# A change to a kernel

A Trainium2 kernel in Tile. Each change is traced through the code before it is run; then its result is given, and at the end why.

## The inputs

From the reference program:

~~~python
kernel_name = 'mk_adaln_ffn_d2_seqx_r4_6b55d6'
~~~

The reference program's inputs, by name, type and shape:

~~~text
x: float32 [16, 256, 512]
cond_2048: float32 [16, 512]
L0_cond_rms_weight: float32 [512]
L0_cond_Wk: float32 [512, 512]
L0_cond_Wo: float32 [512, 512]
L0_cond_ln_gamma: float32 [512]
L0_cond_ln_beta: float32 [512]
L0_ffn_w1: float32 [2048, 512]
L0_ffn_w2: float32 [2048, 512]
L0_ffn_w3: float32 [512, 2048]
L1_ffn_Wr: float32 [512, 8]
L1_ffn_We: float32 [8, 512, 512]
L1_ffn_be: float32 [8, 512]
~~~

## The kernel

This version passes the check below.

~~~python
from contextlib import ExitStack
import numpy as np
import concourse.bass as bass
import concourse.tile as tile
from concourse import mybir
from concourse._compat import with_exitstack
from concourse.bass_types import dram_disjoint_views
F32 = mybir.dt.float32
BF16 = mybir.dt.bfloat16
I32 = mybir.dt.int32
U32 = mybir.dt.uint32
F8 = mybir.dt.float8e4
ET = mybir.EngineType
AF = mybir.ActivationFunctionType
ALU = mybir.AluOpType
AX = mybir.AxisListType
P = 128
MAGIC = 12582912.0
BIG = 3.0e38
TOP = 2
PH = 8
NBLK = 8
FAR = 1.0e6
LATE = PH
@with_exitstack
def adaln_ffn_kernel(ctx: ExitStack, tc: tile.TileContext, t: dict, out: bass.AP):
    nc = tc.nc
    x = t["x"]
    NB, _, _, C = x.shape
    B, NT = t["batch_of"].shape[1], NB * P * PH
    S = NT // B
    KC = C // P
    FF = t["w1T"].shape[1]
    KF = FF // P
    NF = FF // 512
    NE = t["We"].shape[0]
    RB = B // NB
    UR = P // RB
    UA = S // NBLK // PH
    AB = P // UA
    GC = P // PH
    NG = C // GC
    TAPS = t["cond"].shape[0]
    LAGS = TAPS // PH + 1
    assert UR * RB == P and S == UR * PH and AB * UA == P and TAPS % PH == 0
    x_v = x
    out_v = out[0:NT, :].rearrange("(n u p) c -> n u p c", u=P, p=PH)
    ROW = C + 3
    UPDATES = range(1, NB + 1)
    NS = TOP * NT // P + NE - 1
    RS = NT + P
    const = ctx.enter_context(tc.tile_pool(name="const", bufs=1))
    small = ctx.enter_context(tc.tile_pool(name="small", bufs=2))
    xp = ctx.enter_context(tc.tile_pool(name="xp", bufs=2))
    first_c = tc.alloc_tile_pool(name="first_c", bufs=1, side="right")
    work = tc.alloc_tile_pool(name="work", bufs=2, side="right")
    dram = ctx.enter_context(tc.tile_pool(name="dram", bufs=1, space=bass.MemoryType.DRAM))
    ps_mm = ctx.enter_context(tc.tile_pool(name="ps_mm", bufs=4, space=bass.MemoryType.PSUM))
    ps_o = ctx.enter_context(tc.tile_pool(name="ps_o", bufs=1, space=bass.MemoryType.PSUM))
    ps_t = ctx.enter_context(tc.tile_pool(name="ps_t", bufs=2, space=bass.MemoryType.PSUM))
    ps_c = ctx.enter_context(tc.tile_pool(name="ps_c", bufs=1, space=bass.MemoryType.PSUM))
    def psum(pool, shape, dtype=F32):
        return pool.tile(shape, dtype, name="acc_ps", tag="ps")
    sync = mybir.DependencyInfo(mybir.DependencyClass.Sync, mybir.DependencyReason.DATA)
    in_turn = mybir.DependencyInfo(mybir.DependencyClass.NoSync, mybir.DependencyReason.DATA)
    def given(pool, name, shape, engine):
        it = pool.tile(shape, F32, name=name)
        engine.dma_start(out=it, in_=t[name])
        return it
    ident = given(const, "ident", [P, P], nc.sync)
    ident16 = const.tile([P, P], BF16, name="ident16")
    nc.vector.tensor_copy(ident16, ident)
    ones = const.tile([P, P], F32, name="ones")
    nc.vector.memset(ones, 1.0)
    neg_half = const.tile([P, 2], F32, name="neg_half")
    nc.vector.memset(neg_half, -0.5)
    neg_magic = const.tile([P, 1], F32, name="neg_magic")
    nc.vector.memset(neg_magic, -MAGIC)
    w1q = first_c.tile([P, KC, FF], F8, name="w1q")
    w2q = first_c.tile([P, KC, FF], F8, name="w2q")
    w3q = first_c.tile([P, KF, C], F8, name="w3q")
    wm = [const.tile([P, 1], F32, name=f"wm{i}") for i in range(3)]
    gamma = first_c.tile([P, C], F32, name="gamma")
    beta = first_c.tile([P, C], F32, name="beta")
    def inv_sqrt(y, a):
        return nc.gpsimd.tensor_tensor(y, a, neg_half[: a.shape[0], : a.shape[1]], ALU.pow)
    proj_d = dram.tile([B, C], F32, name="proj_d")
    routed = nc.dram_tensor("routed", (NE * RS + P, ROW), F32, kind="Internal").ap()
    to_read, *rv = dram_disjoint_views(routed[:, :], TOP * PH * NB + NE + 2)
    rv = iter(rv)
    routings = []
    out_x1, *add_v = dram_disjoint_views(out, 1 + 2 * NS)
    add_v = iter(add_v)
    stored = []
    X = [None] * NB
    def load_x(n, engine):
        X[n] = xp.tile([P, PH, C], F32, tag="x", name="xt")
        for p in range(0, PH, 2):
            engine.dma_start(out=X[n][:, p : p + 2, :], in_=x_v[n][:, p : p + 2, :])
    cond = tc.alloc_tile_pool(name="cond", bufs=1)
    load_x(0, nc.sync)
    wk = cond.tile([P, KC, C], F32, name="wk")
    nc.sync.dma_start(out=wk, in_=t["WkT"].rearrange("(k p) f -> p k f", p=P))
    blk = given(cond, "blk", [P, t["blk"].shape[1]], nc.scalar)
    rms_c = given(cond, "rms_c", [P, KC], nc.scalar)
    query_c = given(cond, "query_c", [P, KC], nc.scalar)
    batch_of = given(cond, "batch_of", [P, B], nc.scalar)
    wo = cond.tile([P, KC, C], F32, name="wo")
    minus_half = cond.tile([1, AB * (NB - 1)], F32, name="minus_half")
    nc.gpsimd.memset(minus_half, -0.5)
    nc.gpsimd.tensor_tensor(minus_half[:, 0:1], ones[0:1, 0:1], neg_half[0:1, 0:1], ALU.pow)
    nc.gpsimd.memset(minus_half[:, 0:1], -0.5)
    big = tc.alloc_tile_pool(name="big", bufs=2)
    def order_behind(late, *early):
        for it in early:
            tc.add_manual_dep(late.ins, it.ins.name, in_turn, reason="an engine's order")
    class Weight:
        def __init__(self, i, name, wq, by_rows):
            self.i, self.wq, self.by_rows = i, wq, by_rows
            self.width = wq.shape[1] * wq.shape[2]
            self.st = big.tile(list(wq.shape), F32, tag="big", name="st")
            self.part = small.tile([P, 4], F32, tag="part", bufs=3, name="part")
            src = t[name].rearrange("(k p) f -> p k f", p=P)
            for c in range(4):
                nc.sync.dma_start(out=self.chunk(self.st, c), in_=self.chunk(src, c))
            self.acts = {}
        def chunk(self, it, c):
            if self.by_rows:
                return it[:, bass.ts(c, it.shape[1] // 4), :]
            return it[:, :, bass.ts(c, it.shape[2] // 4)]
        def sums(self, on_vector=()):
            for c in range(4):
                chunk, part = self.chunk(self.st, c), self.part[:, c : c + 1]
                if c in on_vector:
                    nc.vector.tensor_reduce(part, chunk, AX.XY, ALU.add, apply_absolute_value=True)
                else:
                    junk = work.tile([P, 4, 512], BF16, tag="hq", name="junk")
                    self.acts[c] = nc.scalar.activation(junk, chunk, AF.Abs, accum_out=part)
            tot_ps = psum(ps_t, [P, 4])
            nc.tensor.matmul(tot_ps, lhsT=ones, rhs=self.part, start=True, stop=True)
            tot = small.tile([P, 1], F32, tag="s1", bufs=3)
            nc.vector.tensor_reduce(tot, tot_ps, AX.X, ALU.add)
            nc.vector.tensor_scalar(wm[self.i], tot, 1.0 / (P * self.width), 1e-5, ALU.mult, ALU.max)
            self.scale = const.tile([P, 1], F32, name=f"wscale{self.i}")
            nc.vector.reciprocal(self.scale, wm[self.i])
        def quantise(self, c, *behind):
            s = self.chunk(self.st, c)
            d = nc.vector.tensor_scalar(s, s, self.scale, 1.0, ALU.mult, ALU.min)
            order_behind(d, *behind)
            nc.vector.tensor_scalar(s, s, -1.0, MAGIC, ALU.max, ALU.add)
            nc.scalar.activation(
                self.chunk(self.wq, c), s, AF.Identity, bias=neg_magic, saturate=False
            )
    marks, pb_ps = {}, []
    pbs = [None] * NB
    def phase_sum(engine, xs, less_urgent=False):
        it = cond.tile([P, C], F32, tag="phase_sum", bufs=NB - 1, name="phase_sum")
        for ps in (range(1, PH // 2), range(PH // 2, PH)):
            for p in ps:
                a = engine.tensor_tensor(it, xs[:, 0, :] if p == 1 else it, xs[:, p, :], ALU.add)
                if less_urgent and p == ps[0]:
                    order_behind(a, last_small[-1])
            yield it
    def attention(n0, n1, sums):
        R = (n1 - n0) * AB
        b0, nb = n0 * RB, (n1 - n0) * RB
        spans = [blk[:, AB * (NB - 2 - i) : AB * (NB - 2 - i) + R] for i in range(n1 - n0)]
        ends = [{"start": i == 0, "stop": i == n1 - n0 - 1} for i in range(n1 - n0)]
        brT_ps = psum(ps_t, [P, KC, R])
        for k in range(KC):
            for xs, mark, end in zip(sums, spans, ends):
                nc.tensor.matmul(brT_ps[:, k, :], lhsT=xs[:, bass.ts(k, P)], rhs=mark, **end)
        brT = cond.tile([P, KC, R], F32, tag="brT")
        nc.vector.tensor_copy(brT, brT_ps)
        yield
        kT_ps = psum(ps_c, [P, KC, R])
        for f in range(KC):
            for k in range(KC):
                nc.tensor.matmul(
                    kT_ps[:, f, :], lhsT=wk[:, k, bass.ts(f, P)], rhs=brT[:, k, :],
                    start=(k == 0), stop=(k == KC - 1),
                )
        sq = cond.tile([P, KC, R], F32, tag="sq")
        nc.scalar.activation(sq, kT_ps, AF.Square)
        kT = cond.tile([P, KC, R], F32, tag="kT")
        nc.vector.tensor_copy(kT, kT_ps)
        yield
        br_ps = psum(ps_o, [R, C])
        for xs, mark, end in zip(sums, spans, ends):
            nc.tensor.matmul(br_ps, lhsT=mark, rhs=xs, **end)
        br = cond.tile([R, C], F32, tag="br")
        nc.scalar.copy(br, br_ps)
        row_ps = psum(ps_t, [1, 2, R])
        for f in range(KC):
            nc.tensor.matmul(
                row_ps[:, 0, :], lhsT=ones[:, 0:1], rhs=sq[:, f, :], start=(f == 0), stop=(f == KC - 1)
            )
        for f in range(KC):
            nc.tensor.matmul(
                row_ps[:, 1, :], lhsT=wq[:, f : f + 1], rhs=kT[:, f, :], start=(f == 0), stop=(f == KC - 1)
            )
        krms = cond.tile([1, R], F32, tag="krms")
        nc.vector.tensor_scalar(krms, row_ps[:, 0, :], 1.0 / C, 1e-6, ALU.mult, ALU.add)
        nc.gpsimd.tensor_tensor(krms, krms, minus_half[:, 0:R], ALU.pow)
        yield
        rows = [1, nb, NBLK]
        row = cond.tile(rows, F32, tag="row")
        nc.vector.tensor_tensor(row.rearrange("o b n -> o (b n)"), row_ps[:, 1, :], krms, ALU.mult)
        rmax = cond.tile([1, nb, 1], F32, tag="rmax")
        nc.vector.tensor_reduce(rmax, row, AX.X, ALU.max)
        nc.vector.tensor_tensor(row, row, rmax.broadcast_to(rows), ALU.subtract)
        rexp = cond.tile(rows, F32, tag="rexp")
        marks["exp", n0] = nc.scalar.activation(rexp, row, AF.Exp)
        rsum = cond.tile([1, nb, 1], F32, tag="rsum")
        nc.vector.tensor_reduce(rsum, rexp, AX.X, ALU.add)
        nc.vector.reciprocal(rsum, rsum)
        attn = cond.tile(rows, F32, tag="attn")
        nc.vector.tensor_tensor(attn, rexp, rsum.broadcast_to(rows), ALU.mult)
        yield
        col_ps = psum(ps_t, [R, 1])
        nc.tensor.matmul(
            col_ps, lhsT=attn.rearrange("o b n -> o (b n)"), rhs=ones[0:1, 0:1], start=True, stop=True
        )
        col = small.tile([R, 1], F32, tag="s1", bufs=3)
        nc.vector.tensor_copy(col, col_ps)
        amat = cond.tile([R, nb], F32, tag="amat")
        nc.vector.tensor_scalar(amat, batch_of[:R, :nb], col, None, ALU.mult)
        att_ps = psum(ps_t, [P, KC, nb])
        for k in range(KC):
            nc.tensor.matmul(
                att_ps[:, k, :], lhsT=br[:, bass.ts(k, P)], rhs=amat, start=True, stop=True
            )
        if n0 == 0:
            each = [P, KC, UR, nb]
            att = cond.tile(each, F32, tag="att_each")
            nc.vector.tensor_copy(att, att_ps.unsqueeze(2).broadcast_to(each))
            att = att.rearrange("p k u b -> p k (u b)")
        else:
            att = cond.tile([P, KC, nb], F32, tag="att")
            nc.vector.tensor_copy(att, att_ps)
        yield
        proj_ps = psum(ps_c, [att.shape[2], C])
        for k in range(KC):
            nc.tensor.matmul(
                proj_ps, lhsT=att[:, k, :], rhs=wo[:, k, :], start=(k == 0), stop=(k == KC - 1)
            )
        if n0 == 0:
            pbs[0] = work.tile([P, C], F32, tag="pb", bufs=1, name="pb")
            marks["pb"] = nc.scalar.copy(pbs[0], proj_ps)
            pb_ps.append(proj_ps)
        else:
            proj = cond.tile([nb, C], F32, tag="proj")
            nc.vector.tensor_copy(proj, proj_ps)
            nc.sync.dma_start(out=proj_d[b0 : b0 + nb, :], in_=proj)
        yield
    last_small = []
    def quant_scale(ss, mx, width, n):
        ms = small.tile([P, n], F32, tag=f"ms{n}")
        nc.gpsimd.tensor_scalar(ms, ss, 1.0 / width, 1e-6, ALU.mult, ALU.add)
        r = small.tile([P, n], F32, tag=f"r{n}")
        last_small.append(inv_sqrt(r, ms))
        am = small.tile([P, n], F32, tag=f"am{n}")
        nc.vector.tensor_tensor(am, mx, r, ALU.mult)
        dq = small.tile([P, n], F32, tag=f"dq{n}")
        nc.vector.tensor_scalar(dq, am, 1e-5, 1.0 / 127.0, ALU.max, ALU.mult)
        iq = small.tile([P, n], F32, tag=f"iq{n}")
        nc.vector.reciprocal(iq, dq)
        sc = small.tile([P, n], F32, tag=f"sc{n}")
        nc.vector.tensor_tensor(sc, iq, r, ALU.mult)
        return sc, dq
    norm = {}
    qTs = {}
    hs, hqs, hqTs, c3s = {}, {}, {}, {}
    def layernorm(i):
        n, p0 = divmod(2 * i, PH)
        if p0 == 0 and n > 0:
            pbs[n] = work.tile([P, C], F32, tag="pb", bufs=1, name="pb")
            for r in range(RB):
                nc.sync.dma_start(
                    out=pbs[n][r:P:RB, :], in_=proj_d[n * RB + r].partition_broadcast(UR)
                )
        xt = X[n][:, p0 : p0 + 2, :]
        y = work.tile([P, 2, C], F32, tag="y", bufs=1)
        st = small.tile([P, 2, 6], F32, tag="bn")
        mv = small.tile([P, 2, 2], F32, tag="mv")
        for j in range(2):
            adder = nc.vector if i == 0 else nc.gpsimd
            adder.tensor_tensor(y[:, j, :], xt[:, j, :], pbs[n] if i else pb_ps[0], ALU.add)
            nc.vector.bn_stats(st[:, j, :], y[:, j, :])
            marks["stats", i] = nc.vector.bn_aggr(mv[:, j, :], st[:, j, :])
        ve = small.tile([P, 2], F32, tag="ve")
        nc.gpsimd.tensor_scalar(ve, mv[:, :, 1], 1e-6, 1.0, ALU.add, ALU.mult)
        rstd = small.tile([P, 2], F32, tag="rstd")
        inv_sqrt(rstd, ve)
        q = work.tile([P, 2, C], BF16, tag="q", bufs=1)
        ss = small.tile([P, 2], F32, tag="ss")
        for j in range(2):
            yj = y[:, j, :]
            nc.vector.scalar_tensor_tensor(yj, yj, mv[:, j, 0:1], gamma, ALU.subtract, ALU.mult)
            nc.vector.scalar_tensor_tensor(yj, yj, rstd[:, j : j + 1], beta, ALU.mult, ALU.add)
            nc.scalar.activation(q[:, j, :], yj, AF.Square, accum_out=ss[:, j : j + 1])
        mx = small.tile([P, 2], F32, tag="mx")
        marks["max", i] = nc.vector.tensor_reduce(mx, y, AX.X, ALU.max, apply_absolute_value=True)
        sc, dq = quant_scale(ss, mx, C, 2)
        for j in range(2):
            yj = y[:, j, :]
            nc.vector.tensor_scalar(yj, yj, sc[:, j : j + 1], MAGIC, ALU.mult, ALU.add)
        nc.scalar.activation(q, y, AF.Identity, bias=neg_magic)
        norm[i] = [q, dq]
    def turn_q(i):
        q, dq = norm[i]
        qT_ps = psum(ps_t, [P, KC, 2 * P], BF16)
        for k in range(KC):
            for j in range(2):
                nc.tensor.transpose(qT_ps[:, k, bass.ts(j, P)], q[:, j, bass.ts(k, P)], ident16)
        qTs[i] = work.tile([P, KC, 2 * P], BF16, tag="qT", name="qT")
        nc.scalar.copy(qTs[i], qT_ps)
        for w in range(2):
            c = small.tile([P, 2], F32, tag=f"c{w}", name="c")
            nc.vector.tensor_scalar(c, dq, wm[w], None, ALU.mult)
            norm[i].append(c)
    def glu(m, f):
        i, j = divmod(m, 2)
        if f == 0:
            hs[m] = work.tile([P, FF], F32, tag="h", name="h")
        c1, c2 = norm[i][2:]
        acc = []
        for wq in (w1q, w2q):
            acc.append(psum(ps_mm, [P, 512]))
            for k in range(KC):
                nc.tensor.matmul(
                    acc[-1], lhsT=qTs[i][:, k, bass.ts(j, P)], rhs=wq[:, k, bass.ts(f, 512)],
                    start=(k == 0), stop=(k == KC - 1),
                )
        h = hs[m][:, bass.ts(f, 512)]
        nc.scalar.activation(h, acc[0], AF.Silu, scale=c1[:, j : j + 1])
        nc.vector.scalar_tensor_tensor(h, acc[1], c2[:, j : j + 1], h, ALU.mult, ALU.mult)
    def quant_h(m):
        h = hs.pop(m)
        hq = hqs[m] = work.tile([P, FF], BF16, tag="hq", name="hq")
        hss = small.tile([P, 1], F32, tag="hss")
        nc.scalar.activation(hq, h, AF.Square, accum_out=hss)
        hmx = small.tile([P, 1], F32, tag="hmx")
        nc.vector.tensor_reduce(hmx, h, AX.X, ALU.max, apply_absolute_value=True)
        hsc, hdq = quant_scale(hss, hmx, FF, 1)
        c3s[m] = small.tile([P, 1], F32, tag="c3", bufs=3, name="c3")
        nc.vector.tensor_tensor(c3s[m], hdq, wm[2], ALU.mult)
        nc.vector.tensor_scalar(h, h, hsc, MAGIC, ALU.mult, ALU.add)
        nc.scalar.activation(hq, h, AF.Identity, bias=neg_magic)
    def turn_h(m):
        hq = hqs.pop(m)
        half = KF // 2
        hqTs[m] = []
        for hf in range(2):
            hT_ps = psum(ps_t, [P, half, P], BF16)
            for k in range(half):
                nc.tensor.transpose(hT_ps[:, k, :], hq[:, bass.ts(hf * half + k, P)], ident16)
            hqT = work.tile([P, half, P], BF16, tag="hqT", name="hqT")
            nc.scalar.copy(hqT, hT_ps)
            hqTs[m].append(hqT)
    def down(m):
        n, p = divmod(m, PH)
        half = KF // 2
        hqT = hqTs.pop(m)
        o_ps = psum(ps_o, [P, C])
        for k in range(KF):
            nc.tensor.matmul(
                o_ps, lhsT=hqT[k // half][:, k % half, :], rhs=w3q[:, k, :],
                start=(k == 0), stop=(k == KF - 1),
            )
        xj = X[n][:, p, :]
        nc.vector.scalar_tensor_tensor(xj, o_ps, c3s.pop(m), xj, ALU.mult, ALU.add)
        if p % 2:
            stored.append(nc.sync.dma_start(out=out_x1_v[n][:, p - 1 : p + 1, :], in_=X[n][:, p - 1 : p + 1, :]))
    out_x1_v = out_x1[0:NT, :].rearrange("(n u p) c -> n u p c", u=P, p=PH)
    NM = NB * PH
    STEPS, AHEAD = 6 * PH, 6 + 2
    def ffn():
        for m in range(NM + 2):
            for f in range(NF):
                if m < NM:
                    glu(m, f)
                yield
                if f == 0:
                    if m >= 2:
                        down(m - 2)
                    yield
                if f == 1 and m % 2 == 0 and m // 2 + 1 < NM // 2:
                    layernorm(m // 2 + 1)
            if 0 < m <= NM:
                turn_h(m - 1)
            if m < NM:
                quant_h(m)
            if m % 2 and m // 2 + 1 < NM // 2:
                turn_q(m // 2 + 1)
            yield
    weights = [Weight(0, "w1T", w1q, False)]
    nc.sync.dma_start(out=wo, in_=t["WoT"].rearrange("(k p) f -> p k f", p=P))
    nc.sync.dma_start(out=gamma, in_=t["ln_g"].partition_broadcast(P))
    nc.sync.dma_start(out=beta, in_=t["ln_b"].partition_broadcast(P))
    weights.append(Weight(1, "w2T", w2q, False))
    load_x(1, nc.sync)
    wq = cond.tile([P, KC], F32, name="wq")
    nc.vector.tensor_tensor(wq, rms_c, query_c, ALU.mult)
    with tc.high_priority():
        for _ in attention(0, 1, [[*phase_sum(nc.vector, X[0])][-1]]):
            pass
        layernorm(0)
    weights[0].sums(on_vector=(1, 2))
    order_behind(marks["exp", 0], weights[0].acts[3])
    weights[1].sums()
    order_behind(weights[1].acts[0], marks["exp", 0])
    for c in range(4):
        weights[0].quantise(c, *([marks["stats", 0]] if c >= 2 else []))
    turn_q(0)
    for c in range(4):
        weights[1].quantise(c, marks["max", 0])
    weights.append(Weight(2, "w3T", w3q, True))
    weights[2].sums(on_vector=(1, 3))
    for c in range(4):
        weights[2].quantise(c)
    later = big.tile([P, NB - 2, PH, C], F32, tag="big", name="later")
    for n in range(2, NB):
        for p in range(0, PH, 4):
            nc.sync.dma_start(out=later[:, n - 2, p : p + 4, :], in_=x_v[n][:, p : p + 4, :])
    def later_attention():
        sums = []
        for xs in (X[1], *(later[:, i] for i in range(NB - 2))):
            for it in phase_sum(nc.gpsimd, xs, True):
                yield
            sums.append(it)
        yield from attention(1, NB, sums)
    def together(*streams):
        todo = [[0, n, it] for n, it in streams]
        while todo:
            t = min(todo, key=lambda t: t[0] / t[1])
            t[0] += 1
            if next(t[2], StopIteration) is StopIteration:
                todo.remove(t)
    def part(it, n):
        for _ in range(n):
            if next(it, StopIteration) is StopIteration:
                return
            yield
    first_layer = ffn()
    together((STEPS + AHEAD, part(first_layer, STEPS + AHEAD)), (17, later_attention()))
    big.release()
    cond.release()
    last = ctx.enter_context(tc.tile_pool(name="last", bufs=1))
    we = last.tile([P, NE, KC, C], F32, name="we")
    for e in range(NE):
        nc.gpsimd.dma_start(out=we[:, e], in_=t["We"][e].rearrange("(k p) f -> p k f", p=P))
    wr = last.tile([P, KC, NE], F32, name="wr")
    nc.sync.dma_start(out=wr, in_=t["Wr"].rearrange("(k p) e -> p k e", p=P))
    descend = given(last, "descend", [P, NE], nc.sync)
    before = given(last, "before", [P, P], nc.sync)
    ids = given(last, "ids", [P, NT // P], nc.sync)
    region = given(last, "region", [P, NE], nc.sync)
    index = given(last, "index", [P, NE], nc.sync)
    part_no = given(last, "part_no", [P, 2 + LATE], nc.sync)
    table = last.tile([P, 3], F32, name="table")
    def empty_rows(pool):
        it = pool.tile([P, ROW], F32, tag="y", bufs=1, name="empty")
        nc.gpsimd.memset(it, 0.0)
        nc.gpsimd.memset(it[:, C : C + TOP], FAR)
        return it
    empty = empty_rows(work)
    routings.append(nc.scalar.dma_start(out=next(rv)[NE * RS : NE * RS + P, :], in_=empty))
    for i in range(LATE):
        nc.scalar.dma_start(out=out_x1[NT + P * i : NT + P * (i + 1), :], in_=empty[:, 0:C])
    conv_p = ctx.enter_context(tc.tile_pool(name="conv_p", bufs=2))
    moe = ctx.enter_context(tc.tile_pool(name="moe", bufs=2))
    tabp = ctx.enter_context(tc.tile_pool(name="tabp", bufs=1))
    G4 = 4
    HALO = (LAGS - 1) * RB
    haloed = [conv_p.tile([P, G4, HALO + P], F32, name=f"xT{i}", bufs=1) for i in range(2)]
    for xT in haloed:
        nc.gpsimd.memset(xT[:, :, 0:HALO], 0.0)
    def conv(n, banks):
        got = {}
        grouped = X[n].rearrange("p a (j g) -> p g (a j)", g=NG)
        def turn(c):
            xT_ps = psum(ps_t, [P, G4, P])
            for g in range(G4):
                nc.tensor.transpose(xT_ps[:, g, :], grouped[:, c * G4 + g, :], ident)
            xT = haloed[c % 2]
            nc.scalar.copy(xT[:, :, HALO:], xT_ps)
            taps = []
            for g in range(c * G4, (c + 1) * G4):
                taps.append(conv_p.tile([P, LAGS, P], F32, tag="taps", bufs=5, name="taps"))
                nc.sync.dma_start(out=taps[-1], in_=t["toep"][:, g])
            got[c] = xT, taps
        turn(0)
        yield
        for c in range(NG // G4):
            if c + 1 < NG // G4:
                turn(c + 1)
            xT, taps = got.pop(c)
            cv_ps = psum(banks, [P, G4, P])
            for g in range(G4):
                for lag in range(LAGS):
                    at = HALO - RB * lag
                    nc.tensor.matmul(
                        cv_ps[:, g, :], lhsT=xT[:, g, at : at + P], rhs=taps[g][:, lag, :],
                        start=(lag == 0), stop=(lag == LAGS - 1),
                    )
            nc.vector.tensor_copy(grouped[:, c * G4 : (c + 1) * G4, :], cv_ps)
            yield
    CONV_STEPS = 1 + NG // G4
    full = [P, PH, NE]
    both = [P, TOP, PH, NE]
    def top(v, sel):
        m = small.tile([P, PH, 1], F32, tag="m")
        nc.vector.tensor_reduce(m, v, AX.X, ALU.max)
        eq = tabp.tile(full, F32, tag="eq")
        nc.vector.tensor_tensor(eq, v, m.broadcast_to(full), ALU.is_equal)
        nc.vector.tensor_tensor(eq, eq, descend.unsqueeze(1).broadcast_to(full), ALU.mult)
        lead = small.tile([P, PH, 1], F32, tag="lead")
        nc.vector.tensor_reduce(lead, eq, AX.X, ALU.max)
        nc.vector.tensor_tensor(sel, eq, lead.broadcast_to(full), ALU.is_equal)
        return m
    state = {"next": region, "full": None, "listed": None}
    def route(n, pool, pays):
        cv = X[n]
        lg_ps = psum(ps_o, full)
        cvTs = {}
        def turn(p):
            cT_ps = psum(ps_t, [P, KC, P])
            for k in range(KC):
                nc.tensor.transpose(cT_ps[:, k, :], cv[:, p, bass.ts(k, P)], ident)
            cvTs[p] = moe.tile([P, KC, P], F32, tag="xT", name="cvT")
            nc.scalar.copy(cvTs[p], cT_ps)
        turn(0)
        yield
        for p in range(PH):
            if p + 1 < PH:
                turn(p + 1)
            cvT = cvTs.pop(p)
            for k in range(KC):
                nc.tensor.matmul(
                    lg_ps[:, p, :], lhsT=cvT[:, k, :], rhs=wr[:, k, :], start=(k == 0), stop=(k == KC - 1)
                )
            yield
        lg = tabp.tile(full, F32, tag="lg")
        nc.vector.tensor_copy(lg, lg_ps)
        sel = tabp.tile(both, F32, tag="sel")
        m1 = top(lg, sel[:, 0])
        nc.vector.scalar_tensor_tensor(lg, sel[:, 0], -BIG, lg, ALU.mult, ALU.add)
        m2 = top(lg, sel[:, 1])
        dm = small.tile([P, PH, 1], F32, tag="dm")
        nc.vector.tensor_tensor(dm, m1, m2, ALU.subtract)
        th = small.tile([P, PH], F32, tag="th")
        nc.scalar.activation(th, dm.rearrange("p j o -> p (j o)"), AF.Tanh, scale=0.5)
        ends = tabp.tile([P, TOP, PH, 3], F32, tag="ends")
        nc.vector.tensor_scalar(ends[:, 0, :, 2], th, 0.5, 0.5, ALU.mult, ALU.add)
        nc.vector.tensor_scalar(ends[:, 1, :, 2], th, -0.5, 0.5, ALU.mult, ALU.add)
        nc.gpsimd.memset(ends[:, :, :, 0:2], FAR)
        for i in range(TOP):
            nc.gpsimd.tensor_copy(ends[:, i, :, i], ids[:, n * PH : (n + 1) * PH])
        picked = tabp.tile(full, F32, tag="picked")
        nc.vector.tensor_tensor(picked, sel[:, 0], sel[:, 1], ALU.add)
        sums = picked
        for d in (1, 2, 4):
            nxt = tabp.tile(full, F32, tag=f"sums{d % 4}")
            nc.vector.tensor_copy(nxt[:, 0:d], sums[:, 0:d])
            nc.vector.tensor_tensor(nxt[:, d:PH], sums[:, d:PH], sums[:, 0 : PH - d], ALU.add)
            sums = nxt
        mine = sums[:, PH - 1, :]
        rk_ps = psum(ps_o, [P, 2, NE])
        nc.tensor.matmul(rk_ps[:, 0, :], lhsT=before, rhs=mine, start=True, stop=True)
        nc.tensor.matmul(rk_ps[:, 1, :], lhsT=ones, rhs=mine, start=True, stop=True)
        base = state["next"]
        at = tabp.tile([P, NE], F32, tag="at")
        nc.vector.tensor_tensor(at, rk_ps[:, 0, :], base, ALU.add)
        nxt = state["next"] = small.tile([P, NE], F32, tag="next", name="nxt")
        nc.vector.tensor_tensor(nxt, rk_ps[:, 1, :], base, ALU.add)
        nc.vector.tensor_tensor(sums, sums, picked, ALU.subtract)
        nc.vector.tensor_tensor(sums, sums, at.unsqueeze(1).broadcast_to(full), ALU.add)
        nc.vector.tensor_tensor(sel, sel, sums.unsqueeze(1).broadcast_to(both), ALU.mult)
        slot = tabp.tile([P, TOP, PH], U32, tag="slot")
        with nc.allow_low_precision(reason="whole numbers below 2**24"):
            nc.vector.tensor_reduce(slot, sel, AX.X, ALU.add)
        yield
        for p in range(PH):
            for i in range(TOP):
                pay = pool.tile([P, ROW], F32, tag="pay", bufs=pays, name="pay")
                nc.scalar.activation(pay[:, 0:C], cv[:, p, :], AF.Identity, scale=ends[:, i, p, 2:3])
                nc.gpsimd.tensor_copy(pay[:, C:ROW], ends[:, i, p, :])
                routings.append(nc.gpsimd.indirect_dma_start(
                    out=next(rv), out_offset=bass.IndirectOffsetOnAxis(ap=slot[:, i, p : p + 1], axis=0),
                    in_=pay[:, :], in_offset=None,
                ))
            yield
    ROUTE_STEPS = 1 + PH + 1 + PH
    nc.vector.memset(table, 0.0)
    def append(n, first):
        end = tabp.tile([P, NE], F32, tag="t_end", bufs=2)
        start = state["listed"]
        if start is None:
            start = tabp.tile([P, 1], F32, tag="t_zero")
            nc.vector.memset(start, 0.0)
        nc.vector.tensor_tensor_scan(end, ones[:, 0:NE], n, start, ALU.mult, ALU.add)
        beg = tabp.tile([P, NE], F32, tag="t_beg")
        nc.vector.tensor_tensor(beg, end, n, ALU.subtract)
        state["listed"] = end[:, NE - 1 : NE]
        gt = tabp.tile([P, NE], F32, tag="t_gt")
        nc.vector.tensor_scalar(gt, end, part_no[:, 0:1], None, ALU.is_gt)
        hit = tabp.tile([P, NE], F32, tag="t_hit")
        nc.vector.scalar_tensor_tensor(hit, beg, part_no[:, 0:1], gt, ALU.is_le, ALU.mult)
        off = tabp.tile([P, NE], F32, tag="t_off")
        nc.vector.scalar_tensor_tensor(off, beg, -float(P), first, ALU.mult, ALU.add)
        nc.vector.tensor_scalar(off, off, part_no[:, 1:2], None, ALU.add)
        new = tabp.tile([P, 3], F32, tag="t_new")
        hit3 = tabp.tile([P, 3, NE], F32, tag="t_hit3")
        nc.vector.tensor_tensor(hit3[:, 0], hit, off, ALU.mult)
        nc.vector.tensor_tensor(hit3[:, 1], hit, index, ALU.mult)
        nc.vector.tensor_copy(hit3[:, 2], hit)
        nc.vector.tensor_reduce(new, hit3, AX.X, ALU.add)
        nc.vector.tensor_tensor(table, table, new, ALU.add)
    def update(final):
        filled = tabp.tile([P, NE], F32, tag="t_filled")
        nc.vector.tensor_tensor(filled, state["next"], region, ALU.subtract)
        if final:
            behind_i = tabp.tile([P, NE], I32, tag="t_behind")
            nc.vector.tensor_copy(behind_i, state["next"])
        low = tabp.tile([P, NE], F32, tag="t_low")
        nc.vector.tensor_scalar(low, filled, 1.0 / P, -0.5 + 0.5 / P, ALU.mult, ALU.add)
        nc.vector.tensor_scalar(low, low, MAGIC, None, ALU.add)
        tiles = tabp.tile([P, NE], F32, tag="t_tiles", bufs=2)
        nc.vector.tensor_scalar(tiles, low, -MAGIC, None, ALU.add)
        n, first = tiles, region
        if state["full"] is not None:
            n = tabp.tile([P, NE], F32, tag="t_n")
            nc.vector.tensor_tensor(n, tiles, state["full"], ALU.subtract)
            first = tabp.tile([P, NE], F32, tag="t_first")
            nc.vector.scalar_tensor_tensor(first, state["full"], float(P), region, ALU.mult, ALU.add)
        append(n, first)
        state["full"] = tiles
        if final:
            empty = empty_rows(tail)
            for e in range(NE):
                r = nc.values_load(
                    behind_i[0:1, e : e + 1], engines=[ET.SP], min_val=0, max_val=NE * RS - P,
                    skip_runtime_bounds_check_because="no region has more than NT rows filled",
                )
                routings.append(nc.sync.dma_start(out=next(rv)[bass.ds(r, P), :], in_=empty))
            some = tabp.tile([P, NE], F32, tag="t_some")
            nc.vector.tensor_scalar(some, filled, 1.0 / P, None, ALU.mult)
            nc.vector.tensor_tensor(some, some, tiles, ALU.is_gt)
            first = tabp.tile([P, NE], F32, tag="t_first")
            nc.vector.scalar_tensor_tensor(first, tiles, float(P), region, ALU.mult, ALU.add)
            append(some, first)
            none = tabp.tile([P, 1], F32, tag="t_none")
            nc.vector.tensor_scalar(none, table[:, 2:3], -1.0, 1.0, ALU.mult, ALU.add)
            nc.vector.scalar_tensor_tensor(
                table[:, 0:1], none, float(NE * RS), table[:, 0:1], ALU.mult, ALU.add
            )
        rhs = tabp.tile([P, 2, NS], F32, tag="t_rhs", name="rhs")
        for i in range(2):
            nc.vector.tensor_scalar(rhs[:, i, :], ident[:, 0:NS], table[:, i : i + 1], None, ALU.mult)
        sp_ps = psum(ps_o, [P, 2, NS])
        nc.tensor.matmul(
            sp_ps.rearrange("p a s -> p (a s)"), lhsT=ones, rhs=rhs.rearrange("p a s -> p (a s)"),
            start=True, stop=True,
        )
        tab = tabp.tile([P, 2, NS], I32, tag="t_tab", bufs=2)
        nc.vector.tensor_copy(tab, sp_ps)
        return tab
    class Adds:
        def __init__(self):
            self.before, self.turn = [], []
        def next(self, *after):
            self.before, self.turn = [*self.turn, *after], []
        def __call__(self, view, ye, idx):
            d = nc.gpsimd.indirect_dma_start(
                out=view, out_offset=bass.IndirectOffsetOnAxis(ap=idx, axis=0),
                in_=ye, in_offset=None, compute_op=ALU.add,
            )
            for it in self.before:
                tc.add_manual_dep(d.ins, it.ins.name, sync, reason="turns of adding to the output's rows")
            self.turn.append(d)
    adds = Adds()
    def experts(s0, s1, tab, rows_in, written, pool, ahead, results, late=False):
        why = "the table holds rows and experts of its own making"
        pool = pools[pool]
        got = {}
        held = []
        def load(s):
            xg = pool.tile([P, ROW], F32, tag="xg", bufs=ahead, name="xg")
            r = nc.values_load(
                tab[0:1, 0, s : s + 1], engines=[ET.SP], min_val=0, max_val=NE * RS,
                skip_runtime_bounds_check_because=why,
            )
            d = nc.sync.dma_start(out=xg, in_=to_read[bass.ds(r, P), :])
            for it in written:
                tc.add_manual_dep(d.ins, it.ins.name, sync, reason="the rows of full tiles are there")
            got[s] = [xg]
        def turn(s):
            xg = got[s].pop(0)
            xT_ps = psum(ps_t, [P, KC, P])
            for k in range(KC):
                nc.tensor.transpose(xT_ps[:, k, :], xg[:, bass.ts(k, P)], ident)
            xT = moe.tile([P, KC, P], F32, tag="xT", name="xT")
            nc.scalar.copy(xT, xT_ps)
            ends = small.tile([P, 3], F32, tag="xe", bufs=3, name="xe")
            nc.vector.tensor_copy(ends, xg[:, C:ROW])
            oi = small.tile([P, TOP], U32, tag="oi", bufs=2 * LATE + 3, name="oi")
            spare = part_no[:, 2 + s % LATE : 3 + s % LATE]
            if late:
                nc.vector.tensor_scalar(oi, ends[:, 0:TOP], spare, None, ALU.min)
            else:
                nc.vector.scalar_tensor_tensor(
                    oi[:, 0:1], ends[:, 0:1], spare, ends[:, 1:2], ALU.min, ALU.min
                )
            got[s] += [xT, ends, oi]
        def load_bias(s):
            e = nc.values_load(
                tab[0:1, 1, s : s + 1], engines=[ET.SP], min_val=0, max_val=NE - 1,
                skip_runtime_bounds_check_because=why,
            )
            bias = moe.tile([P, C], F32, tag="bias", bufs=2, name="bias")
            nc.sync.dma_start(
                out=bias, in_=t["be"][bass.ds(e, 1), :].rearrange("o c -> (o c)").partition_broadcast(P)
            )
            got[s].append(bias)
        for s in range(s0, min(s0 + ahead, s1)):
            load(s)
        turn(s0)
        yield
        late_y = None
        for s in range(s0, s1):
            if s + ahead < s1:
                load(s + ahead)
            if biases is None:
                load_bias(s)
            if s + 1 < s1:
                turn(s + 1)
            yield
            xT, ends, oi, *bias = got.pop(s)
            e = nc.values_load(
                tab[0:1, 1, s : s + 1], engines=[ET.PE], min_val=0, max_val=NE - 1,
                skip_runtime_bounds_check_because=why,
            )
            e_ps = psum(ps_mm, [P, C])
            for k in range(KC):
                last_mm = nc.tensor.matmul(
                    e_ps, lhsT=xT[:, k, :], rhs=we[:, bass.ds(e, 1), k, :].rearrange("p o f -> p (o f)"),
                    start=(k == 0), stop=(k == KC - 1),
                )
                if k == 1:
                    yield
            if late:
                if (s - s0) % PH == 0:
                    late_y = xp.tile([P, PH, C], F32, tag="x", name="late_y")
                ye = late_y[:, (s - s0) % PH, :]
            else:
                ye = pool.tile([P, C], F32, tag="ye", bufs=results, name="ye")
            if biases is None:
                bias = bias[0]
            else:
                e = nc.values_load(
                    tab[0:1, 1, s : s + 1], engines=[ET.DVE], min_val=0, max_val=NE - 1,
                    skip_runtime_bounds_check_because=why,
                )
                bias = biases[:, bass.ds(e, 1), :].rearrange("p o f -> p (o f)")
            nc.vector.scalar_tensor_tensor(ye, bias, ends[:, 2:3], e_ps, ALU.mult, ALU.add)
            held.append((ye, oi))
            if late:
                if (s - s0) % PH == 0:
                    adds.next(*(rows_in if s == s0 else ()))
                adds(next(add_v), ye, oi[:, 0:1])
                if (s - s0) % PH == PH - 1 or s + 1 == s1:
                    adds.next()
                    for y, i in held:
                        adds(next(add_v), y, i[:, 1:2])
                    held.clear()
            else:
                while len(held) > (s + 1 < s1):
                    y, i = held.pop(0)
                    adds.next(last_mm, *rows_in)
                    rows_in = []
                    adds(next(add_v), y, i[:, 0:1])
            yield
    def steps(s0, s1):
        return 1 + 3 * (s1 - s0)
    def behind(n, banks, pool, pays):
        yield from conv(n, banks)
        yield from route(n, pool, pays)
        if n + 2 < NB:
            load_x(n + 2, nc.sync)
    behind_steps = CONV_STEPS + ROUTE_STEPS
    pools = {"moe": moe}
    biases = None
    done = 0
    moe_steps, moe_part = 0, None
    for n in range(1, NB + 1):
        if n < NB:
            streams = [(behind_steps * 2, behind(n - 1, ps_c, conv_p, 2))]
            streams.append((STEPS, part(first_layer, STEPS)))
            if moe_part is not None:
                streams.append((moe_steps, moe_part))
            together(*streams)
        else:
            for _ in first_layer:
                pass
            work.release()
            first_c.release()
            tail = pools["tail"] = ctx.enter_context(tc.tile_pool(name="tail", bufs=1, side="right"))
            biases = tail.tile([P, NE, C], F32, name="biases")
            nc.scalar.dma_start(
                out=biases.rearrange("p e c -> p (e c)"),
                in_=t["be"].rearrange("e c -> (e c)").partition_broadcast(P),
            )
            rest = behind(n - 1, ps_mm, tail, 6)
            head = CONV_STEPS + 1 + PH + 1
            together((head, part(rest, head)), (15, part(moe_part, 15)))
            together((behind_steps - head, rest), (moe_steps - 15, moe_part))
        tab = update(n == NB)
        end = NS if n == NB else TOP * P * PH * n // P - (NE - 1)
        moe_steps = steps(done, end)
        moe_part = experts(
            done, end, tab, list(stored[: PH // 2 * n]), list(routings),
            *(("tail", 6, 8) if n >= NB - 1 else ("moe", 3, 2)), late=n == NB,
        )
        done = end
    for _ in moe_part:
        pass
def _constants(b, s, ne):
    p = np.arange(P)
    nt = b * s
    nb = nt // (P * PH)
    rb = b // nb
    ab = rb * NBLK
    blk = np.zeros((P, ab * (2 * nb - 3)), np.float32)
    blk[p, ab * (nb - 2) + p % rb * NBLK + p // rb // (P // ab)] = 1.0
    batch_of = (p[:, None] // NBLK == np.arange(b)[None, :]).astype(np.float32)
    descend = np.broadcast_to(np.arange(ne, 0, -1, dtype=np.float32), (P, ne))
    e = np.broadcast_to(np.arange(ne, dtype=np.float32), (P, ne))
    n, ph = np.divmod(np.arange(nt // P), PH)
    spare = [nt + P * i + p for i in range(LATE)]
    return {
        "ident": np.eye(P, dtype=np.float32),
        "blk": blk,
        "batch_of": batch_of,
        "descend": descend,
        "before": (p[:, None] < p[None, :]).astype(np.float32),
        "ids": (n[None, :] * P * PH + p[:, None] * PH + ph[None, :]).astype(np.float32),
        "region": e * (nt + P),
        "index": e,
        "part_no": np.stack([p, P * p, *spare], 1).astype(np.float32),
    }
def _toeplitz(taps):
    n, c = taps.shape
    gc = P // PH
    lags = n // PH + 1
    t = np.zeros((PH, gc, c // gc, lags, PH, gc), taps.dtype)
    ch = np.arange(gc)
    for i in range(PH):
        for o in range(PH):
            for lag in range(lags):
                d = PH * lag + o - i
                if 0 <= d < n:
                    t[i, ch, :, lag, o, ch] = taps[n - 1 - d].reshape(gc, c // gc)
    return t.reshape(P, c // gc, lags, P)
def kernel(**inputs):
    import concourse.bacc as bacc
    from concourse.bass_utils import run_bass_kernel_spmd
    a = {k: np.asarray(v) for k, v in inputs.items()}
    x, we = a["x"], a["L1_ffn_We"]
    b, s, c = x.shape
    rb = P * PH // s
    given = {
        "x": x.reshape(b // rb, rb, s // PH, PH, c).transpose(0, 2, 1, 3, 4).reshape(-1, P, PH, c),
        "cond": a["cond_2048"],
        "toep": _toeplitz(a["cond_2048"]),
        "rms_c": a["L0_cond_rms_weight"].reshape(-1, P).T,
        "query_c": a["cond_2048"][1].reshape(-1, P).T,
        "WkT": a["L0_cond_Wk"].T,
        "WoT": a["L0_cond_Wo"].T,
        "ln_g": a["L0_cond_ln_gamma"],
        "ln_b": a["L0_cond_ln_beta"],
        "w1T": a["L0_ffn_w1"].T,
        "w2T": a["L0_ffn_w2"].T,
        "w3T": a["L0_ffn_w3"].T,
        "Wr": a["L1_ffn_Wr"],
        "We": we,
        "be": a["L1_ffn_be"],
        **_constants(b, s, we.shape[0]),
    }
    given = {k: np.ascontiguousarray(v) for k, v in given.items()}
    nc = bacc.Bacc("TRN2", target_bir_lowering=False, num_devices=1)
    t = {
        k: nc.dram_tensor(f"in_{k}", v.shape, mybir.dt.from_np(v.dtype), kind="ExternalInput").ap()
        for k, v in given.items()
    }
    n = b * s
    out = nc.dram_tensor(
        "out_0", (n + LATE * P, c), mybir.dt.from_np(x.dtype), kind="ExternalOutput"
    ).ap()
    with tile.TileContext(nc) as tc:
        adaln_ffn_kernel(tc, t, out)
    r = run_bass_kernel_spmd(nc, [{f"in_{k}": v for k, v in given.items()}], core_ids=[0])
    y = r.results[0]["out_0"][:n].reshape(b // rb, s // PH, rb, PH, c)
    return np.ascontiguousarray(y.transpose(0, 2, 1, 3, 4)).reshape(x.shape)
~~~

## The check

Each version is built for the chip and then run in the instruction-level simulator with its race detector on. The run must end, and the outputs must be finite and agree with the reference within bounds. A version can fail by a data race, a semaphore race, a deadlock, NaN or inf, wrong values, a read of memory that it has not written, or a refusal by the build. The simulator fills memory that was never written with NaN and refuses most reads of bytes that still belong to an earlier tile. Tile gives a tile its slot at its first write; tiles of one tag take their slots in the order in which the code first writes them, while other ready work may be reordered; a deadlock over slots is found when the kernel is built.

## Change 1, to the kernel above

~~~diff
--- before.py
+++ after.py
@@ -123,19 +123,17 @@
             src = t[name].rearrange("(k p) f -> p k f", p=P)
             for c in range(4):
                 nc.sync.dma_start(out=self.chunk(self.st, c), in_=self.chunk(src, c))
-            self.acts = {}
         def chunk(self, it, c):
             if self.by_rows:
                 return it[:, bass.ts(c, it.shape[1] // 4), :]
             return it[:, :, bass.ts(c, it.shape[2] // 4)]
-        def sums(self, on_vector=()):
-            for c in range(4):
-                chunk, part = self.chunk(self.st, c), self.part[:, c : c + 1]
-                if c in on_vector:
-                    nc.vector.tensor_reduce(part, chunk, AX.XY, ALU.add, apply_absolute_value=True)
-                else:
-                    junk = work.tile([P, 4, 512], BF16, tag="hq", name="junk")
-                    self.acts[c] = nc.scalar.activation(junk, chunk, AF.Abs, accum_out=part)
+        def abs_sum(self, c, engine):
+            chunk, part = self.chunk(self.st, c), self.part[:, c : c + 1]
+            if engine is nc.vector:
+                return nc.vector.tensor_reduce(part, chunk, AX.XY, ALU.add, apply_absolute_value=True)
+            junk = work.tile([P, 4, 512], BF16, tag="hq", name="junk")
+            return nc.scalar.activation(junk, chunk, AF.Abs, accum_out=part)
+        def scale_from_sums(self):
             tot_ps = psum(ps_t, [P, 4])
             nc.tensor.matmul(tot_ps, lhsT=ones, rhs=self.part, start=True, stop=True)
             tot = small.tile([P, 1], F32, tag="s1", bufs=3)
@@ -143,6 +141,13 @@
             nc.vector.tensor_scalar(wm[self.i], tot, 1.0 / (P * self.width), 1e-5, ALU.mult, ALU.max)
             self.scale = const.tile([P, 1], F32, name=f"wscale{self.i}")
             nc.vector.reciprocal(self.scale, wm[self.i])
+        def quantise_with_pool(self, c):
+            s = self.chunk(self.st, c)
+            nc.vector.tensor_scalar(s, s, self.scale, MAGIC, ALU.mult, ALU.add)
+            nc.gpsimd.tensor_scalar(s, s, MAGIC + 1.0, MAGIC - 1.0, ALU.min, ALU.max)
+            nc.scalar.activation(
+                self.chunk(self.wq, c), s, AF.Identity, bias=neg_magic, saturate=False
+            )
         def quantise(self, c, *behind):
             s = self.chunk(self.st, c)
             d = nc.vector.tensor_scalar(s, s, self.scale, 1.0, ALU.mult, ALU.min)
@@ -176,18 +181,18 @@
         kT_ps = psum(ps_c, [P, KC, R])
         for f in range(KC):
             for k in range(KC):
-                nc.tensor.matmul(
+                last = nc.tensor.matmul(
                     kT_ps[:, f, :], lhsT=wk[:, k, bass.ts(f, P)], rhs=brT[:, k, :],
                     start=(k == 0), stop=(k == KC - 1),
                 )
         sq = cond.tile([P, KC, R], F32, tag="sq")
         nc.scalar.activation(sq, kT_ps, AF.Square)
         kT = cond.tile([P, KC, R], F32, tag="kT")
-        nc.vector.tensor_copy(kT, kT_ps)
+        marks["kT", n0] = nc.vector.tensor_copy(kT, kT_ps)
         yield
         br_ps = psum(ps_o, [R, C])
         for xs, mark, end in zip(sums, spans, ends):
-            nc.tensor.matmul(br_ps, lhsT=mark, rhs=xs, **end)
+            order_behind(nc.tensor.matmul(br_ps, lhsT=mark, rhs=xs, **end), last)
         br = cond.tile([R, C], F32, tag="br")
         nc.scalar.copy(br, br_ps)
         row_ps = psum(ps_t, [1, 2, R])
@@ -200,7 +205,7 @@
                 row_ps[:, 1, :], lhsT=wq[:, f : f + 1], rhs=kT[:, f, :], start=(f == 0), stop=(f == KC - 1)
             )
         krms = cond.tile([1, R], F32, tag="krms")
-        nc.vector.tensor_scalar(krms, row_ps[:, 0, :], 1.0 / C, 1e-6, ALU.mult, ALU.add)
+        marks["krms", n0] = nc.vector.tensor_scalar(krms, row_ps[:, 0, :], 1.0 / C, 1e-6, ALU.mult, ALU.add)
         nc.gpsimd.tensor_tensor(krms, krms, minus_half[:, 0:R], ALU.pow)
         yield
         rows = [1, nb, NBLK]
@@ -333,8 +338,8 @@
                     start=(k == 0), stop=(k == KC - 1),
                 )
         h = hs[m][:, bass.ts(f, 512)]
-        nc.scalar.activation(h, acc[0], AF.Silu, scale=c1[:, j : j + 1])
-        nc.vector.scalar_tensor_tensor(h, acc[1], c2[:, j : j + 1], h, ALU.mult, ALU.mult)
+        marks["silu", m] = nc.scalar.activation(h, acc[0], AF.Silu, scale=c1[:, j : j + 1])
+        marks["glu", m] = nc.vector.scalar_tensor_tensor(h, acc[1], c2[:, j : j + 1], h, ALU.mult, ALU.mult)
     def quant_h(m):
         h = hs.pop(m)
         hq = hqs[m] = work.tile([P, FF], BF16, tag="hq", name="hq")
@@ -402,27 +407,49 @@
     load_x(1, nc.sync)
     wq = cond.tile([P, KC], F32, name="wq")
     nc.vector.tensor_tensor(wq, rms_c, query_c, ALU.mult)
+    w1, w2 = weights
     with tc.high_priority():
-        for _ in attention(0, 1, [[*phase_sum(nc.vector, X[0])][-1]]):
+        sums = [*phase_sum(nc.vector, X[0])][-1]
+        it = attention(0, 1, [sums])
+        next(it)
+        red = w1.abs_sum(1, nc.vector)
+        w1.abs_sum(0, nc.scalar)
+        next(it)
+        order_behind(marks["kT", 0], red)
+        red = w1.abs_sum(2, nc.vector)
+        act = w1.abs_sum(3, nc.scalar)
+        next(it)
+        order_behind(marks["krms", 0], red)
+        next(it)
+        order_behind(marks["exp", 0], act)
+        for _ in it:
             pass
         layernorm(0)
-    weights[0].sums(on_vector=(1, 2))
-    order_behind(marks["exp", 0], weights[0].acts[3])
-    weights[1].sums()
-    order_behind(weights[1].acts[0], marks["exp", 0])
+    w1.scale_from_sums()
     for c in range(4):
-        weights[0].quantise(c, *([marks["stats", 0]] if c >= 2 else []))
+        order_behind(w2.abs_sum(c, nc.scalar), marks["exp", 0])
+    w2.scale_from_sums()
+    for c in range(4):
+        w1.quantise(c, *([marks["stats", 0]] if c >= 2 else []))
     turn_q(0)
     for c in range(4):
-        weights[1].quantise(c, marks["max", 0])
-    weights.append(Weight(2, "w3T", w3q, True))
-    weights[2].sums(on_vector=(1, 3))
-    for c in range(4):
-        weights[2].quantise(c)
+        w2.quantise(c, marks["max", 0])
+    w3 = Weight(2, "w3T", w3q, True)
     later = big.tile([P, NB - 2, PH, C], F32, tag="big", name="later")
     for n in range(2, NB):
         for p in range(0, PH, 4):
             nc.sync.dma_start(out=later[:, n - 2, p : p + 4, :], in_=x_v[n][:, p : p + 4, :])
+    def third_weight():
+        yield
+        yield
+        for c in range(2):
+            order_behind(w3.abs_sum(c, nc.scalar), marks["silu", 0])
+            order_behind(w3.abs_sum(2 + c, nc.vector), marks["glu", 0])
+            yield
+        w3.scale_from_sums()
+        for c in range(4):
+            w3.quantise_with_pool(c)
+        yield
     def later_attention():
         sums = []
         for xs in (X[1], *(later[:, i] for i in range(NB - 2))):
@@ -443,7 +470,7 @@
                 return
             yield
     first_layer = ffn()
-    together((STEPS + AHEAD, part(first_layer, STEPS + AHEAD)), (17, later_attention()))
+    together((STEPS + AHEAD, part(first_layer, STEPS + AHEAD)), (17, later_attention()), (24, third_weight()))
     big.release()
     cond.release()
     last = ctx.enter_context(tc.tile_pool(name="last", bufs=1))
~~~

### Trace

1. The diff, hunk by hunk.
   - `Weight.sums` is split into `abs_sum` (tag "hq" junk, one `part` column) and `scale_from_sums` (`tot_ps` in `ps_t`, tag "s1", `wm[i]`, `wscale{i}`).
   - `quantise_with_pool` is new: DVE multiply-add, Pool min/max, then ACT into `wq`.
   - `attention` names the last kT matmul `last`, records marks for kT and krms, and puts the `br_ps` matmuls behind `last`.
   - `glu` records `marks["silu", m]` and `marks["glu", m]`.
   - The w1 sums move between the steps of the first attention. The w2 sums go behind `exp`.
   - w3's `Weight` stays in place, but its sums, scale and quantising move into the generator `third_weight`.
   - `together` receives `(24, third_weight())` as a third stream.

2. Sizes. `junk` is `[P, 4, 512]` and must match `chunk`. For w1 a chunk is `[P, KC, FF/4]`, so KC = 4 and FF = 2048. Then C = 512, KF = 16 and NF = 4. This agrees with `STEPS = 6 * PH`: one value of m in `ffn` yields NF + 2 = 6 times. For w3 by rows a chunk is `[P, 16/4, 512]`, the same shape.

3. Are all `part` columns of w1 filled before its scale? The calls are `abs_sum(1, nc.vector)`, `abs_sum(0, nc.scalar)`, `abs_sum(2, nc.vector)` and `abs_sum(3, nc.scalar)`, then `w1.scale_from_sums()`. All four columns are covered. For w2 the loop covers 0 to 3. For w3, c = 0 and 1 cover 0, 2, 1 and 3. This closes.

4. Do the new order edges form a cycle? Each points from a later-traced instruction to an earlier one on the same engine.
   - The kT copy and krms (DVE) go behind a DVE reduce.
   - `exp` (ACT) goes behind the ACT sum of chunk 3.
   - The w2 sums (ACT) go behind `exp`.
   - The `br_ps` matmuls (PE) go behind `last`, which is local to `attention` because it is assigned there, so the later pool of that name does not interfere.

   All edges point backwards, so they add no cycle among themselves.

5. Slots of tag "big", bufs=2. The tiles are w1, w2, w3 and `later`, in that order. w3 takes w1's slot after `w1.quantise`. `later` takes w2's slot after `w2.quantise`. Both releases depend on work traced before those tiles' first writes, and w3 can stay live beside `later`. `together` exhausts every stream before `big.release()`. No deadlock here.

6. Pool operands. `nc.gpsimd.tensor_scalar(s, s, MAGIC + 1.0, MAGIC - 1.0, ALU.min, ALU.max)` works on `s`, a chunk of an SBUF tile. The Trainium skill denies Pool access to PSUM, and none is used. Arithmetic: fp32 spacing near 12582912 is 1, so both bounds are exact and the clamp leaves −1, 0 or 1 after MAGIC is subtracted. Legal and right.

7. When does each stream run? `together` picks the smallest count/weight, with ties to the first listed. The weights are ffn 56, later attention 17, third weight 24. Calls counted from 0:
   - At 0: ffn 0 (`glu(0,0)`), attention 0, third 0 (first bare yield).
   - .0179: ffn 1 (the f == 0 yield). .0357: ffn 2 (`glu(0,1)`). .0417: third 1 (second bare yield).
   - .0536: ffn 3 (`layernorm(1)`, `glu(0,2)`). .0588: attention 1. .0714: ffn 4 (`glu(0,3)`).
   - .0833: third 2 (c = 0). `marks["silu", 0]` and `marks["glu", 0]` exist, so there is no missing key.
   - .0893: ffn 5, which runs `quant_h(0)`.
   - .125: ffn 7, then third 3 (c = 1).
   - .1667: third 4 (`w3.scale_from_sums()` and all `quantise_with_pool`).
   - .196: ffn 11 (`turn_h(0)`, `quant_h(1)`). .232: ffn 13 (`down(0)`).

8. Is w3q written before its first read? `down(0)` is traced at 13/56 = .232, and the four quantise calls at 4/24 = .167. The writes come first and Tile tracks the dependency. This closes for w3q.

9. Tag "hq", bufs=2, with the new interleaving: junk0 (.083), hq0 (.089), junk1 (.125), hq1 (.196). junk1 needs junk0's slot, free after one ACT instruction. hq1 needs junk1's slot, or hq0's after `turn_h(0)`, which is traced before it. No stall.

10. Who else uses results of the moved block? `scale_from_sums` also writes `wm[2]`. Its readers: `turn_q` uses `wm[w]` for w = 0 and 1 only, and both are written before the streams start. `quant_h` has `nc.vector.tensor_tensor(c3s[m], hdq, wm[2], ALU.mult)`. Is `wm[2]` written before the first of these?

    By step 7, `quant_h(0)` is ffn call 5 at .0893, while `w3.scale_from_sums()` is third call 4 at .1667. The read is traced first. `wm` is created by `const.tile([P, 1], F32, name=f"wm{i}")` with no memset, and its only writer is the `tensor_scalar(wm[self.i], ...)` in `scale_from_sums`.

11. Could scheduling repair it? Dependencies follow the order of tracing, so the c3 instruction for m = 0 has no writer to wait for. The later write would wait for the read, or the tile would have no slot at all when read, since a slot comes at the first write. Either way the read finds bytes nobody has written. `quant_h(1)` at .196 comes after the write, so only m = 0 suffers. If the bytes were accepted, `down(0)` would carry the NaN into X[0] at p = 0 and on to the output.

12. Weighing. Edges, "big" slots, "hq" slots, the Pool operands and w3q all close. The read of `wm[2]` in `quant_h(0)` before its only write is fixed by the order of tracing and holds on every schedule. The forecast is a read of never-written memory, met before any NaN could reach an output.

Verdict before the run: it reads memory that it has not written, or goes out of bounds (chance of passing: 3 in 100).

### Result

The version read memory that it had not written, or went out of bounds.

~~~text
RuntimeError: Attempt to read data for sbuf tensor wm2_99 (id: 16) accessed memory that's uninitialized
~~~

## Why change 1 failed

Another version passed the same check. Against the failing version:

~~~diff
--- before.py
+++ after.py
@@ -144,7 +144,7 @@
         def quantise_with_pool(self, c):
             s = self.chunk(self.st, c)
             nc.vector.tensor_scalar(s, s, self.scale, MAGIC, ALU.mult, ALU.add)
-            nc.gpsimd.tensor_scalar(s, s, MAGIC + 1.0, MAGIC - 1.0, ALU.min, ALU.max)
+            marks["w3"] = nc.gpsimd.tensor_scalar(s, s, MAGIC + 1.0, MAGIC - 1.0, ALU.min, ALU.max)
             nc.scalar.activation(
                 self.chunk(self.wq, c), s, AF.Identity, bias=neg_magic, saturate=False
             )
@@ -164,7 +164,7 @@
             for p in ps:
                 a = engine.tensor_tensor(it, xs[:, 0, :] if p == 1 else it, xs[:, p, :], ALU.add)
                 if less_urgent and p == ps[0]:
-                    order_behind(a, last_small[-1])
+                    order_behind(a, last_small[-1], *([marks["w3"]] if "w3" in marks else []))
             yield it
     def attention(n0, n1, sums):
         R = (n1 - n0) * AB
@@ -348,12 +348,14 @@
         hmx = small.tile([P, 1], F32, tag="hmx")
         nc.vector.tensor_reduce(hmx, h, AX.X, ALU.max, apply_absolute_value=True)
         hsc, hdq = quant_scale(hss, hmx, FF, 1)
-        c3s[m] = small.tile([P, 1], F32, tag="c3", bufs=3, name="c3")
-        nc.vector.tensor_tensor(c3s[m], hdq, wm[2], ALU.mult)
+        c3s[m] = hdq
         nc.vector.tensor_scalar(h, h, hsc, MAGIC, ALU.mult, ALU.add)
         nc.scalar.activation(hq, h, AF.Identity, bias=neg_magic)
     def turn_h(m):
         hq = hqs.pop(m)
+        hdq = c3s[m]
+        c3s[m] = small.tile([P, 1], F32, tag="c3", bufs=3, name="c3")
+        nc.vector.tensor_tensor(c3s[m], hdq, wm[2], ALU.mult)
         half = KF // 2
         hqTs[m] = []
         for hf in range(2):
@@ -452,6 +454,8 @@
         yield
     def later_attention():
         sums = []
+        yield
+        yield
         for xs in (X[1], *(later[:, i] for i in range(NB - 2))):
             for it in phase_sum(nc.gpsimd, xs, True):
                 yield
@@ -470,7 +474,7 @@
                 return
             yield
     first_layer = ffn()
-    together((STEPS + AHEAD, part(first_layer, STEPS + AHEAD)), (17, later_attention()), (24, third_weight()))
+    together((STEPS + AHEAD, part(first_layer, STEPS + AHEAD)), (21, later_attention()), (24, third_weight()))
     big.release()
     cond.release()
     last = ctx.enter_context(tc.tile_pool(name="last", bufs=1))
~~~

The message names `wm2_99`, the third tile of `wm = [const.tile([P, 1], F32, name=f"wm{i}") for i in range(3)]`. Its only writer is the `tensor_scalar(wm[self.i], ...)` now in `scale_from_sums`. Before the change, `weights[2].sums(on_vector=(1, 3))` ran that write before the streams started, which protected the reader.

The change moves it into `third_weight`, weight 24. There `w3.scale_from_sums()` runs at the fifth call, 4/24 = .167. `ffn`, weight 56, reaches `quant_h(0)` at its sixth call, 5/56 = .089, and traces `nc.vector.tensor_tensor(c3s[m], hdq, wm[2], ALU.mult)` there. Tile derives dependencies in tracing order, so that read has no writer to wait for.

The rule comes from the stated check and the message: most reads of unwritten bytes are refused, this one among them.

The repair puts `c3s[m] = hdq` in `quant_h` and multiplies by `wm[2]` in `turn_h`; its other lines order or delay the later attention's sums and do not touch `wm[2]`. `turn_h(0)` is traced at 11/56 = .196, after the write and before `down(0)` at 13/56 = .232. That cures the order; it does not merely silence the check.

A chip would be harmed too, by the code (not run): whatever bytes lie there would scale the first `down` result into `X[0]`.

The trace in hindsight. The forecast was right. Step 10 decided it, by asking who else reads what the moved block writes and comparing .0893 with .1667. Recounted from `t[0] / t[1]`: `quant_h(0)` is ffn call 5, the scale is third call 4, and `turn_h(0)` is call 11; all agree. The message settles step 11's open alternative in part: `wm2_99` was readable as a tensor but uninitialized, and the run stopped at that read, so the NaN path into the output stayed not run.

To carry over. When a block is moved into a generator interleaved with others by weight, list every tile it writes, small scale tiles included, and compare the call fraction of each write with that of every first read.
